# A change to a kernel

A Trainium2 kernel in raw Bass. Each change is traced through the code before it is run; then its result is given, and at the end why.

## The inputs

The reference program's inputs, by name, type and shape:

~~~text
x: float32 [64, 128, 256]
adj: int32 [64, 128, 128]
L0_gnn_ln1_g: float32 [256]
L0_gnn_ln1_b: float32 [256]
L0_gnn_ln2_g: float32 [256]
L0_gnn_ln2_b: float32 [256]
L0_gnn_wq: float32 [256, 256]
L0_gnn_bq: float32 [256]
L0_gnn_wk: float32 [256, 256]
L0_gnn_bk: float32 [256]
L0_gnn_wv: float32 [256, 256]
L0_gnn_bv: float32 [256]
L0_gnn_wo: float32 [256, 256]
L0_gnn_bo: float32 [256]
L0_gnn_w1: float32 [256, 1024]
L0_gnn_b1: float32 [1024]
L0_gnn_w2: float32 [1024, 256]
L0_gnn_b2: float32 [256]
L1_gnn_Wq: float32 [256, 256]
L1_gnn_Wk: float32 [256, 256]
L1_gnn_Wv: float32 [256, 256]
L1_gnn_Wo: float32 [256, 256]
L1_gnn_bo: float32 [256]
L1_gnn_gamma: float32 [256]
L1_gnn_beta: float32 [256]
~~~

## The kernel

This version passes the check below. Parts that the changes do not touch are left out, as marked.

~~~python
import concourse.bass as bass
from concourse import mybir
from contextlib import ExitStack
GRAPHS, NODES, D = 64, 128, 256
HEADS = 8
HD = D // HEADS
HIDDEN = 4 * D
PER = 4
GROUPS = GRAPHS // PER + 1
TOK = PER * NODES
KT = D // 128
HT = HIDDEN // 128
HPT = 128 // HD
# ... lines 14 to 20 left out
def size(g):
    return 2 if isinstance(g, int) and g in (0, GROUPS - 1) else PER
def pairs(g):
    return range(size(g) // 2)
def graph0(g):
    return 0 if isinstance(g, int) and g == 0 else PER * g - 2
def pair0(g):
    return 0 if isinstance(g, int) and g == 0 else 2 * g - 1
def ln0(g):
    return 0 if isinstance(g, int) and g == 0 else 13 * g - 6
def ln_end(g):
    return ln0(g) + 3 * size(g) + 1
def is_last(g):
    return isinstance(g, int) and g == GROUPS - 1
def toks(g):
    return slice(0, NODES * size(g))
def of_pair(q):
    return slice(2 * q, 2 * q + 2)
def build(nc, x, adj, ln1_g, ln1_b, ln2_g, ln2_b, wq, bq, wk, bk, wv, bv, wo, bo, w1, b1, w2, b2,
# ... lines 40 to 42 left out
    def group_of(t, inner, g):
        if isinstance(g, int) and g == 0:
            return t[0:2].rearrange(f"b {inner} -> n b {inner[-1]}")
        if isinstance(g, int) and g == GROUPS - 1:
            return t[GRAPHS - 2:GRAPHS].rearrange(f"b {inner} -> n b {inner[-1]}")
        return t[2:GRAPHS - 2].rearrange(f"(g b) {inner} -> g n b {inner[-1]}", b=PER)[g - 1]
    with ExitStack() as ctx:
        def sb(name, shape, dt=f32):
# ... lines 51 to 87 left out
        p_s = sb("p_s", [128, HPT, 4, NODES])
        neg_max = sb("neg_max", [128, HPT, 4])
        psum = sb("psum", [128, HPT, 4])
        rsum = sb("rsum", [128, HPT, 4])
        pT = sb("pT", [128, HPT, 4, NODES])
# ... lines 93 to 101 left out
        vo = sb("vo", [128, PER, D])
        p1 = sb("p1", [128, PER, NODES])
# ... lines 104 to 108 left out
        own = {"x2": xs[:, 0:2, :], "y": xs[:, 2:4, :], "x2T_f": qT, "x2T": nxT, "tT": kT, "vo": x_bo,
               "p1": adj_s, "p1T": bias0}
        usual = {"x2": x2, "y": y, "x2T_f": x2T_f, "x2T": x2T, "tT": tT, "vo": vo, "p1": p1, "p1T": p1T}
        def home(n, g):
            return (own if is_last(g) else usual)[n]
# ... lines 114 to 117 left out
        raw = {"wk": x1[:, 0:KT, :], "wq": x1[:, KT:2 * KT, :], "wv": square(pen1[:, :, :]),
               "wq1": x2[:, 0:KT, :], "wk1": x2[:, KT:2 * KT, :],
               "wv1": square(p1[:, :, :]), "wo1": square(p1T[:, :, :])}
        raw["wo"] = kT[:, :, 2 * NODES:]
        w1_raw = (flat(x2T_f[:, :, :]), flat(tT[:, :, :]))
        w2_raw = (y[:, :, :], vo[:, :, :])
        l1_T = {"wq1": x1_b2[:, 0:KT, :], "wk1": x1_b2[:, KT:2 * KT, :], "wv1": x2[:, 0:KT, :]}
        bv_cols = x1[:, KT, :].rearrange("p (t n) -> p t n", t=KT)
        lns = {n: dict(stats=sb(f"stats{n}", [128, PER, 6]), mv=sb(f"mv{n}", [128, PER, 2]),
                       ve=sb(f"ve{n}", [128, PER]), rstd=sb(f"rstd{n}", [128, PER])) for n in (1, 2, 3, 4)}
        def ln_of(n, g):
            return lns[4 if n == 3 and is_last(g) else n]
        bank = [ctx.enter_context(nc.psum_tensor(f"bank{i}", [128, 512], f32)) for i in range(8)]
        av_bank, wo_bank = 0, 1
        up_bank = (4, 5, 6, 7)
# ... lines 133 to 144 stand in the diff
        w_load = {n: sem(f"{n}_load") for n in ("wk", "wq", "wv", "wo", "w1", "w2", "l1")}
        vec_load, row_load, bo_load = sem("vec_load"), sem("row_load"), sem("bo_load")
        x0_load, x_load = sem("x0_load"), sem("x_load")
        adj_load = sem("adj_load")
# ... lines 149 to 165 left out
        act_k, act_q, act_v = sem("act_k"), sem("act_q"), sem("act_v")
        act_p, act_pT = sem("act_p"), sem("act_pT")
# ... lines 168 to 171 left out
        act_t, act_vo = sem("act_t"), sem("act_vo")
        act_p1, act_p1T = sem("act_p1"), sem("act_p1T")
        ln_dve = {n: sem(f"ln{n}_dve") for n in (1, 2, 3)}
# ... lines 175 to 181 left out
        dve_t, dve_vo = sem("dve_t"), sem("dve_vo")
        dve_s1, dve_r1 = sem("dve_s1"), sem("dve_r1")
        dve_y = sem("dve_y")
# ... lines 185 to 196 left out
        def _(sp):
            def load_x(g):
                if not (isinstance(g, int) and g <= 1):
                    sp.wait_ge(ln_dve[1], ln0(g))
# ... lines 201 to 235 left out
            with sp.Fori(4, GROUPS - 1) as g:
# ... lines 237 to 239 left out
            load_adj(GROUPS - 1)
            load_x(GROUPS - 1)
            for g in range(GROUPS - 4, GROUPS - 2):
                store(g)
            sp.wait_ge(dve_out, PER)
            sp.dma_start(group_of(out, "n d", GROUPS - 2), y[:, :, :]).then_inc(out_store, 16)
            for b in range(2):
                sp.wait_ge(dve_out, PER + b + 1)
                sp.dma_start(out[GRAPHS - 2 + b], home("y", GROUPS - 1)[:, b, :]).then_inc(out_store, 16)
            sp.wait_ge(out_store, 16 * (GROUPS + 1))
        @block.tensor
        def _(pe):
# ... lines 252 to 316 left out
            def norm_transpose(g):
                if isinstance(g, int) and g == 1:
                    pe.wait_ge(act_v, 1)
                    pe.wait_ge(dve_shift, 8)
                pe.wait_ge(ln_dve[1], ln_end(g))
# ... lines 322 to 325 left out
            def project_k(g, m):
                if isinstance(g, int) and g <= 2:
# ... lines 328 to 330 left out
                    elif g == 2:
                        pe.wait_ge(dve_lo, SPLIT["vo1"])
                if m == 1 and not (isinstance(g, int) and g <= 1):
                    pe.wait_ge(act_v, pair0(g) + 1)
# ... lines 335 to 338 left out
            def project_q(g, m, B=False):
                if m == 0:
                    pe.wait_ge(act_k, 2 * g + 1)
                elif B:
# ... lines 343 to 353 left out
                                   t == 0, t == KT - 1)
                last.then_inc(pe_v, 1)
            def scores(g, q):
                if q == 0:
# ... lines 358 to 363 stand in the diff
                    b, t = 2 * q + place // 2, place % 2
                    for r in range(HPT):
                        part = slice(HD * r, HD * r + HD)
                        last = mm(bank[r][:, nodes(place)], qT[part, t, nodes(b)], kT[part, t, nodes(b)],
                                  start=True, stop=True, tile_position=(HD * r, 0))
                last.then_inc(pe_s, 1)
            def p_transpose(g, q):
                for r in range(HPT):
                    pe.wait_ge(dve_p, 4 * (pair0(g) + q) + r + 1)
# ... lines 373 to 379 stand in the diff
                for place in range(4):
                    b, t = 2 * q + place // 2, place % 2
                    for r in range(HPT):
                        last = mm(bank[av_bank][HD * r:HD * r + HD, nodes(place)], v[:, b, HPT * t + r, :],
                                  pT[:, r, place, :], start=True, stop=True, tile_position=(0, HD * r))
                last.then_inc(pe_av, 1)
            def out_project(g, q):
                if isinstance(g, int) and g == 0:
                    pe.wait_ge(dve_wo, 1)
                pe.wait_ge(dve_attn, pair0(g) + q + 1)
                for b in range(2):
                    for t in range(KT):
                        last = mm3(bank[wo_bank][:, row(b)], both(avT, ALL, 2 * b + t), both(wo_p, ALL, t),
# ... lines 393 to 398 stand in the diff
                    pe.wait_ge(act_t, g)
                pe.wait_ge(ln_dve[2], ln_end(g))
                for t in range(KT):
                    for b in range(size(g)):
                        last = tr(bank[at("n2", g)[t]][:, nodes(b)], nx[:, b, 128 * t:128 * t + 128], ident[:, :])
                    last.then_inc(pe_n2T, 1)
            def mlp_up(g, j, A):
                if j == 0:
                    pe.wait_ge(dve_n2T, 2 * g + 2)
# ... lines 408 to 421 stand in the diff
                    last = mm3(bank[at("up", g)[j % 4]][:, toks(g)], both(w1_p, ALL, t, nodes(j)), both(n2T, ALL, t, toks(g)),
                               t == 0, t == KT - 1)
                last.then_inc(pe_up, 1)
            def mlp_down(g, q):
                if q == 0:
                    pe.wait_ge(dve_h, HT * g + 5)
                for b in (2 * q, 2 * q + 1):
                    for j in range(HT):
                        if b == 0:
                            pe.wait_ge(dve_h, HT * g + j + 1)
                        last = mm3(bank[at("down", g)[q]][:, row(b)], both(hT, ALL, j, nodes(b)), both(w2_p, ALL, j),
                                   j == 0, j == HT - 1)
                last.then_inc(pe_down, 1)
            def x2_transpose(g):
                pe.wait_ge(dve_x2, pair0(g) + size(g) // 2)
                for t in range(KT):
                    for b in range(size(g)):
                        last = tr(bank[at("x2", g)[t]][:, nodes(b)], home("x2", g)[:, b, 128 * t:128 * t + 128], ident[:, :])
                    last.then_inc(pe_x2T, 1)
            def t_project(g):
                pe.wait_ge(dve_x2T, 2 * g + 2)
                for m in range(KT):
                    for t in range(KT):
                        last = mm3(bank[at("t", g)[m]][:, toks(g)], both(qk1_p, ALL, t, nodes(m)),
                                   both(home("x2T", g), ALL, t, toks(g)),
                                   t == 0, t == KT - 1)
                    last.then_inc(pe_t, 1)
            def scores1(g, P):
# ... lines 450 to 453 left out
                for b in range(size(g)):
                    for t in range(KT):
                        last = mm(bank[at("s1", g)][:, nodes(b)], home("tT", g)[:, t, nodes(b)], home("x2T_f", g)[:, t, nodes(b)],
                                  start=(t == 0), stop=(t == KT - 1))
                last.then_inc(pe_s1, 1)
            def vo_project(g, q, A):
                if isinstance(g, int) and g == 0:
                    pe.wait_ge(dve_lo, SPLIT["vo1"])
                if A:
                    pe.wait_ge(dve_n2T, 2 * g + 3 + q)
                for b in (2 * q, 2 * q + 1):
                    for t in range(KT):
# ... lines 466 to 487 stand in the diff
                    pe.wait_ge(dve_lo, SPLIT["w1"])
                for j in range(4):
                    if first and j == 3:
                        pe.wait_ge(dve_lo, SPLIT["qk1"])
# ... lines 492 to 501 stand in the diff
                    mlp_up(gb, 6, A)
                if A:
                    out_project(ga, 0)
                if B:
                    mlp_up(gb, 7, A)
                if A2:
# ... lines 508 to 516 left out
                if A2:
# ... lines 518 to 520 left out
                if A2:
                    attend(ga, 1)
# ... lines 523 to 526 left out
                if A2:
# ... lines 528 to 535 left out
                if A:
                    n2_transpose(ga, P, B)
                if B:
                    scores1(gb, P)
                if P:
                    scores(gp, 0)
# ... lines 542 to 560 stand in the diff
                mlp_up(gb, 7, True)
                mlp_down(gb, 0)
                n2_transpose(ga, False, False)
                mlp_down(gb, 1)
                for j in range(4):
                    mlp_up(ga, j, False)
                x2_transpose(gb)
                for j in range(4, HT):
                    mlp_up(ga, j, False)
                t_project(gb)
                scores1(gb, False)
                vo_project(gb, 0, False)
                mlp_down(ga, 0)
                p1_transpose(gb)
                x2_transpose(ga)
                vo_project(gb, 1, False)
                t_project(ga)
                attend1(gb)
                scores1(ga, False)
                vo_project(ga, 0, False)
                p1_transpose(ga)
                attend1(ga)
# ... lines 583 to 605 left out
            attend(0, 0)
# ... lines 607 to 610 left out
            n2_transpose(0, False, False)
            project_q(1, 0)
            project_q(1, 1)
            scores(1, 0)
# ... lines 615 to 626 stand in the diff
            for n, src, k in vectors[:4]:
                act.dma_start(vec_rows[first_col[n]:first_col[n] + k, :], src.rearrange("(t p) -> t p", p=128)).then_inc(vec_load, 16)
            def identity(dst, src, **kw):
                return run(dst, src, ACT.Identity, **kw)
            def high(n, w, gain=None):
                act.wait_ge(w_load[n], 16)
                for t in range(KT):
                    last = run(w[0][:, t, :], raw[n][:, t, :], ACT.Copy, scale=gain[:, t:t + 1])
# ... lines 635 to 657 left out
            def k_copy(g, t):
                act.wait_ge(pe_k, 2 * g + t + 1)
                if t == 0:
                    act.wait_ge(pe_s, pair0(g))
# ... lines 662 to 665 left out
            def v_copy(g, q):
                act.wait_ge(pe_v, pair0(g) + q + 1)
                act.wait_ge(pe_av, pair0(g) - 1 if q == 0 and not (isinstance(g, int) and g < 2) else pair0(g))
                identity(v[:, of_pair(q), :, :],
                         bank[v_bank[q]][:, :].rearrange("p (b h d) -> p b h d", b=2, h=HEADS)).then_inc(act_v, 1)
            def exps(g, q, r):
                act.wait_ge(dve_s, 4 * (pair0(g) + q) + r + 1)
                for place in range(4):
                    last = run(bank[r][:, NODES * place:NODES * place + NODES], p_s[:, r, place, :], ACT.Exp, scale=-1.0,
                               bias=neg_max[:, r, place:place + 1], accum_out=psum[:, r, place:place + 1])
                last.then_inc(act_p, 1)
            def pT_copy(g, q, r):
                act.wait_ge(pe_pT, 4 * (pair0(g) + q) + r + 1)
                run(pT[:, r, :, :], bank[r][:, :].rearrange("p (h n) -> p h n", h=4), ACT.Identity).then_inc(act_pT, 1)
# ... lines 680 to 682 left out
            def attn_high(g, q):
                act.wait_ge(pe_av, pair0(g) + q + 1)
                act.wait_ge(pe_wo, pair0(g) + q)
                identity(avT[0][:, :, :], bank[av_bank][:, :].rearrange("p (h n) -> p h n", h=4)).then_inc(act_attn, 1)
            def n2T_copy(g):
                for t in range(KT):
                    act.wait_ge(pe_n2T, 2 * g + t + 1)
                    identity(n2T[0][:, t, toks(g)], bank[at("n2", g)[t]][:, toks(g)]).then_inc(act_n2T, 1)
            def gelu(g, j):
                act.wait_ge(pe_up, HT * g + j + 1)
                h = bank[at("up", g)[j % 4]][:, toks(g)]
                run(h, h, ACT.Gelu, bias=cols["b1"][:, j:j + 1]).then_inc(act_h, 1)
                act.wait_ge(act_h, HT * g + j + 1)
                act.wait_ge(pe_down, pair0(g))
                identity(hT[0][:, j, toks(g)], h).then_inc(act_h_hi, 1)
            def x2T_copy(g):
                for t in range(KT):
                    act.wait_ge(pe_x2T, 2 * g + t + 1)
                    identity(home("x2T_f", g)[:, t, toks(g)], bank[at("x2", g)[t]][:, toks(g)]).then_inc(act_x2T, 1)
            def x2T_high(g):
                for t in range(KT):
                    act.wait_ge(act_x2T, 2 * g + t + 1)
                    identity(home("x2T", g)[0][:, t, toks(g)], home("x2T_f", g)[:, t, toks(g)]).then_inc(act_x2T_hi, 1)
            def t_copy(g):
                act.wait_ge(pe_t, 2 * g + 1)
                run(home("tT", g)[:, 0, toks(g)], bank[at("t", g)[0]][:, toks(g)], ACT.Identity).then_inc(act_t, 1)
            def exps1(g):
                act.wait_ge(dve_s1, g + 1)
                act.wait_ge(dve_r1, g)
                for b in range(size(g)):
                    p = home("p1", g)[:, b, :]
                    run(p, p, ACT.Exp, scale=-1.0, bias=neg_max1[:, b:b + 1],
                        accum_out=sum1[:, b:b + 1]).then_inc(act_p1, 1)
            def vo_copy(g, q=0):
                act.wait_ge(pe_vo, pair0(g) + q + 1)
                run(home("vo", g)[:, of_pair(q), :], bank[at("vo", g)[q]][:, :].rearrange("p (b d) -> p b d", b=2), ACT.Identity).then_inc(act_vo, 1)
            def p1T_copy(g):
# ... lines 720 to 727 stand in the diff
                    gelu(gb, 0)
                    gelu(gb, 1)
# ... lines 730 to 735 stand in the diff
                if A:
                    attn_high(ga, 0)
                if B:
                    for j in range(5, HT):
                        gelu(gb, j)
                    run(probe[:, :], minus_half[:, 0:1], ACT.Exp)
                if isinstance(gb, int) and gb == 0:
                    layer1_high(1)
                if A2:
                    for r in range(HPT):
                        exps(ga, 1, r)
                if P:
                    nxT_copy(gp)
                if A2:
# ... lines 750 to 753 left out
                if A2:
# ... lines 755 to 761 left out
                if B:
                    t_copy(gb)
                if P:
                    q_copy(gp, 0)
# ... lines 766 to 790 stand in the diff
                for j in range(5, HT):
                    gelu(gb, j)
                n2T_copy(ga)
                for j in range(4):
                    gelu(ga, j)
                x2T_copy(gb)
                x2T_high(gb)
                for j in range(4, HT):
                    gelu(ga, j)
                t_copy(gb)
                run(probe[:, :], minus_half[:, 0:1], ACT.Exp)
                exps1(gb)
                p1T_copy(gb)
                x2T_copy(ga)
                x2T_high(ga)
                vo_copy(gb, 1)
                t_copy(ga)
                exps1(ga)
                vo_copy(ga)
                p1T_copy(ga)
# ... lines 811 to 824 left out
            exps(0, 0, 0)
            v_copy(0, 0)
            for r in range(1, HPT):
                exps(0, 0, r)
# ... lines 829 to 841 left out
            exps(1, 0, 0)
            exps(1, 0, 1)
            v_copy(1, 0)
            v_copy(1, 1)
# ... lines 846 to 857 stand in the diff
            V.memset(minus_half[:, :], -0.5).then_inc(dve_half, 1)
            def low(dst, src, hi, gain=None):
                if gain is None:
                    return V.tensor_tensor(dst, src, hi.bitcast(f32), ALU.subtract)
                return V.scalar_tensor_tensor(out=dst, in0=src, scalar=gain, in1=hi.bitcast(f32),
                                              op0=ALU.mult, op1=ALU.subtract)
            def shifts_kq():
                dve.wait_ge(pe_shift, 1)
                V.tensor_tensor(cols["bk"], bank[2][:, 0:KT], cols["bk"], ALU.add).then_inc(dve_shift, 1)
                V.tensor_tensor(cols["bq"], bank[2][:, KT:2 * KT], cols["bq"], ALU.add).then_inc(dve_shift, 1)
                dve.wait_ge(dve_shift, 3)
                V.tensor_scalar(cols["bq"], cols["bq"], SCALE0, None, ALU.mult).then_inc(dve_shift, 1)
            def shift_v():
                dve.wait_ge(pe_shift, 2)
                V.tensor_tensor(cols["bv"], bank[5][:, 0:KT], cols["bv"], ALU.add).then_inc(dve_shift, 1)
                dve.wait_ge(dve_shift, 5)
                dve.wait_ge(dve_lo, SPLIT["wq"])
                V.tensor_copy(bv_cols, cols["bv"][:, :, None].to_broadcast([128, KT, 128])).then_inc(dve_shift, 1)
            def shift_bo():
                dve.wait_ge(pe_shift, 3)
                dve.wait_ge(bo_load, 16)
                V.tensor_tensor(rows["bo"][:, :], bank[4][:, 0:D], rows["bo"][:, :], ALU.add).then_inc(dve_shift, 1)
            def shifts_up():
                dve.wait_ge(pe_shift, 4)
                V.tensor_tensor(cols["b1"], bank[7][:, 0:HT], cols["b1"], ALU.add).then_inc(dve_shift, 1)
            def low_weight(n, w, gain):
                dve.wait_ge(act_hi, SPLIT[n])
                for t in range(KT):
                    last = low(w[1][:, t, :], raw[n][:, t, :], w[0][:, t, :], gain[:, t:t + 1])
# ... lines 887 to 897 left out
            def l1_copy(i, n):
                dve.wait_ge(pe_l1, 1 + i)
                V.tensor_copy(l1_T[n], bank[l1_bank[i]][:, :].rearrange("p (c d) -> p c d", c=KT)).then_inc(dve_l1, 1)
# ... lines 901 to 904 left out
            def sums(n, g, src, graphs):
                for b in graphs:
                    V.bn_stats(ln_of(n, g)["stats"][:, b, :], src[:, b, :]).then_inc(ln_dve[n], 1)
            def moments(n, g):
                t, s, k = ln_of(n, g), ln_dve[n], size(g)
                dve.wait_ge(s, ln0(g) + k)
                dve.sem_inc(stand_dve, 1)
                for b in range(k):
                    V.bn_aggr(t["mv"][:, b, :], t["stats"][:, b, :]).then_inc(s, 1)
                dve.wait_ge(s, ln0(g) + 2 * k)
                dve.wait_ge(ln_pool[n], g)
                V.tensor_scalar(t["ve"][:, 0:k], t["mv"][:, 0:k, 1], EPS, None, ALU.add).then_inc(s, 1)
            def normed(n, g, src, dst):
                t, s = ln_of(n, g), ln_dve[n]
                dve.wait_ge(ln_pool[n], g + 1)
                dve.sem_inc(stand_dve, 1)
                for b in range(size(g)):
                    V.tensor_scalar(dst[:, b, :], src[:, b, :], t["mv"][:, b, 0:1], t["rstd"][:, b:b + 1],
                                    ALU.subtract, ALU.mult).then_inc(s, 1)
            def x_of(g):
                return x_bo if isinstance(g, int) and g == 0 else xs
            def sums1(g):
                if isinstance(g, int) and g == 0:
# ... lines 928 to 931 left out
            def norm1(g):
                if not (isinstance(g, int) and g < 2):
# ... lines 934 to 939 left out
            def biased(g, q, r):
                dve.wait_ge(pe_s, pair0(g) + q + 1)
                if q == 0 and r == 0:
                    dve.wait_ge(pool_bias, g + 1)
                dve.sem_inc(stand_dve, 1)
                for place in range(4):
                    last = V.tensor_tensor_reduce(
                        p_s[:, r, place, :], bank[r][:, NODES * place:NODES * place + NODES],
                        bias0[:, 2 * q + place // 2, :], -1.0, -3.0 * MASKED, ALU.add, ALU.min, neg_max[:, r, place:place + 1])
                last.then_inc(dve_s, 1)
            def divided(g, q, r):
                count = 4 * (pair0(g) + q) + r + 1
                dve.wait_ge(act_p, count)
                V.reciprocal(rsum[:, r, :], psum[:, r, :]).then_inc(dve_r, 1)
                dve.wait_ge(dve_r, count)
                V.tensor_tensor(p_s[:, r, :, :], bank[r][:, :].rearrange("p (h n) -> p h n", h=4),
                                rsum[:, r, :, None].to_broadcast([128, 4, NODES]), ALU.mult).then_inc(dve_p, 1)
            def pT_copy(g, q, r):
                dve.wait_ge(pe_pT, 4 * (pair0(g) + q) + r + 1)
                V.tensor_copy(pT[:, r, :, :], bank[r][:, :].rearrange("p (h n) -> p h n", h=4)).then_inc(dve_pT, 1)
# ... lines 960 to 962 left out
            def attn_low(g, q):
                dve.wait_ge(act_attn, pair0(g) + q + 1)
                low(avT[1][:, :, :], bank[av_bank][:, :].rearrange("p (h n) -> p h n", h=4),
                    avT[0][:, :, :]).then_inc(dve_attn, 1)
            def residual1(g, q, B):
                dve.wait_ge(pe_wo, pair0(g) + q + 1)
# ... lines 969 to 972 left out
                V.tensor_tensor(x1[:, of_pair(q), :], bank[wo_bank][:, :].rearrange("p (b d) -> p b d", b=2),
                                x_bo[:, of_pair(q), :], ALU.add).then_inc(dve_x1, 1)
            def sums2(g, q):
                dve.wait_ge(dve_x1, pair0(g) + q + 1)
# ... lines 977 to 980 left out
            def n2T_low(g):
                for t in range(KT):
                    dve.wait_ge(act_n2T, 2 * g + t + 1)
                    low(n2T[1][:, t, toks(g)], bank[at("n2", g)[t]][:, toks(g)], n2T[0][:, t, toks(g)]).then_inc(dve_n2T, 1)
            def h_low(g, j):
                dve.wait_ge(act_h_hi, HT * g + j + 1)
                low(hT[1][:, j, toks(g)], bank[at("up", g)[j % 4]][:, toks(g)], hT[0][:, j, toks(g)]).then_inc(dve_h, 1)
            def residual2(g, q):
                dve.wait_ge(pe_down, pair0(g) + q + 1)
                if q == 0:
                    dve.wait_ge(pool_x1b, g + 1)
                    if not is_last(g):
                        dve.wait_ge(dve_y, graph0(g))
                V.tensor_tensor(home("x2", g)[:, of_pair(q), :], bank[at("down", g)[q]][:, :].rearrange("p (b d) -> p b d", b=2),
                                x1_b2[:, of_pair(q), :], ALU.add).then_inc(dve_x2, 1)
            def x2T_low(g):
                for t in range(KT):
                    dve.wait_ge(act_x2T_hi, 2 * g + t + 1)
                    x_p = home("x2T", g)
                    low(x_p[1][:, t, toks(g)], bank[at("x2", g)[t]][:, toks(g)], x_p[0][:, t, toks(g)]).then_inc(dve_x2T, 1)
            def t_copy(g):
                dve.wait_ge(pe_t, 2 * g + 2)
                V.tensor_copy(home("tT", g)[:, 1, toks(g)], bank[at("t", g)[1]][:, toks(g)]).then_inc(dve_t, 1)
            def biased1(g):
# ... lines 1005 to 1007 left out
                for b in range(size(g)):
                    last = V.tensor_tensor_reduce(home("p1", g)[:, b, :], bank[at("s1", g)][:, NODES * b:NODES * b + NODES],
                                                  pen1[:, b, :], -1.0, -3.0 * MASKED, ALU.add, ALU.min, neg_max1[:, b:b + 1])
# ... lines 1011 to 1017 stand in the diff
            def residual3(g, q):
                if q == 0:
                    dve.wait_ge(dve_r1, g + 1)
                    dve.wait_ge(pool_x2b, g + 1)
                    if not is_last(g):
                        dve.wait_ge(out_store, 16 * g)
                dve.wait_ge(pe_av1, pair0(g) + q + 1)
                for b in (2 * q, 2 * q + 1):
                    V.scalar_tensor_tensor(out=home("y", g)[:, b, :], in0=bank[at("av1", g)[q]][:, D * (b % 2):D * (b % 2) + D],
                                           scalar=rsum1[:, b:b + 1], in1=home("x2", g)[:, b, :],
                                           op0=ALU.mult, op1=ALU.add).then_inc(dve_y, 1)
            def sums3(g):
                dve.wait_ge(dve_y, graph0(g) + size(g))
                dve.sem_inc(stand_dve, 1)
                sums(3, g, home("y", g), range(size(g)))
            def norm3(g):
                normed(3, g, home("y", g), home("y", g))
            def gained3(g):
                o, t = home("y", g), ln_of(3, g)
                dve.wait_ge(ln_dve[3], ln0(g) + 2 * size(g))
                dve.wait_ge(row_load, ROWS_ALL)
                for b in range(size(g)):
                    V.scalar_tensor_tensor(out=o[:, b, :], in0=o[:, b, :], scalar=t["mv"][:, b, 0:1], in1=rows["gamma"][:, :],
                                           op0=ALU.subtract, op1=ALU.mult).then_inc(ln_dve[3], 1)
            def shifted3(g):
                o, t = home("y", g), ln_of(3, g)
                dve.wait_ge(ln_pool[3], g + 1)
                dve.wait_ge(ln_dve[3], ln_end(g))
                for b in range(size(g)):
                    V.scalar_tensor_tensor(out=o[:, b, :], in0=o[:, b, :], scalar=t["rstd"][:, b:b + 1], in1=rows["beta"][:, :],
                                           op0=ALU.mult, op1=ALU.add).then_inc(dve_out, 1)
# ... lines 1049 to 1066 stand in the diff
                if A:
# ... lines 1068 to 1077 stand in the diff
                    for j in range(4, HT):
                        h_low(gb, j)
                if A2:
                    biased(ga, 1, 0)
                if P:
                    norm1(gp)
                if A:
                    sums2(ga, 0)
                    if not A2:
                        moments(2, ga)
                if A2:
                    biased(ga, 1, 1)
                    biased(ga, 1, 2)
                    biased(ga, 1, 3)
                    if isinstance(gb, int) and gb == 0:
                        l1_low(1, "vo1", vo1_p, 1.0)
                    divided(ga, 1, 0)
                if B:
                    residual2(gb, 0)
                if A2:
                    divided(ga, 1, 1)
                    divided(ga, 1, 2)
                    divided(ga, 1, 3)
                if P:
                    nxT_low(gp)
                if B and size(gb) > 2:
                    residual2(gb, 1)
# ... lines 1105 to 1122 stand in the diff
                    biased1(gb)
                if P:
# ... lines 1125 to 1156 stand in the diff
                moments(2, ga)
                h_low(gb, 5)
                h_low(gb, 6)
                h_low(gb, 7)
# ... lines 1161 to 1167 stand in the diff
                for j in range(4, HT):
                    h_low(ga, j)
                t_copy(gb)
                biased1(gb)
                vo_copy(gb, 0)
                inverse_sums1(gb)
# ... lines 1174 to 1176 left out
                for q in pairs(gb):
                    residual3(gb, q)
                biased1(ga)
                sums3(gb)
                inverse_sums1(ga)
                moments(3, gb)
                gained3(gb)
                residual3(ga, 0)
                sums3(ga)
                moments(3, ga)
# ... lines 1187 to 1190 left out
            moments(1, 0)
            dve.wait_ge(pe_cols, 1)
            V.tensor_copy(vec_cols[:, :], bank[4][:, 0:COLS]).then_inc(dve_cols, 1)
            dve.wait_ge(dve_cols, 1)
            V.tensor_scalar(ln1_gs[:, :], cols["ln1_g"], SCALE0, None, ALU.mult).then_inc(dve_shift, 1)
# ... lines 1196 to 1202 left out
            moments(1, 1)
            biased(0, 0, 0)
            shift_v()
            for r in range(1, HPT):
                biased(0, 0, r)
# ... lines 1208 to 1210 left out
            divided(0, 0, 0)
            shifts_up()
            divided(0, 0, 1)
            divided(0, 0, 2)
            divided(0, 0, 3)
# ... lines 1216 to 1223 left out
            moments(2, 0)
# ... lines 1225 to 1227 left out
            for r in range(HPT):
                biased(1, 0, r)
            divided(1, 0, 0)
            low_w2(0)
            divided(1, 0, 1)
            divided(1, 0, 2)
            low_w2(1)
            divided(1, 0, 3)
            l1_low(0, "qk1", qk1_p, SCALE1)
            turn(2, 1, 0, None)
            turn(3, 2, 1, 0)
            with dve.Fori(3, GROUPS - 2) as g:
                turn(g + 1, g, g - 1, g - 2)
            turn(GROUPS - 1, GROUPS - 2, GROUPS - 3, GROUPS - 4)
            last_turn(GROUPS - 1, GROUPS - 2, GROUPS - 3)
        @block.gpsimd
        def _(pool):
# ... lines 1245 to 1251 left out
            def rstd(n, g):
                k = size(g)
                pool.wait_ge(ln_dve[n], ln0(g) + 2 * k + 1)
                t = ln_of(n, g)
                P.tensor_tensor(t["rstd"][:, 0:k], t["ve"][:, 0:k], minus_half[:, 0:k], ALU.pow).then_inc(ln_pool[n], 1)
# ... lines 1257 to 1273 left out
            def bias(g):
                k = size(g)
                pool.wait_ge(dve_s, 4 * pair0(g))
# ... lines 1277 to 1279 left out
            def mask1(g):
                k = size(g)
                pool.wait_ge(dve_s1, g)
# ... lines 1283 to 1291 left out
            def first_x_plus_bo():
                pool.wait_ge(ln_dve[1], ln_end(0))
                pool.wait_ge(dve_shift, 7)
                P.tensor_tensor(x_bo[:, 0:2, :], x_bo[:, 0:2, :], row_of("bo", 2), ALU.add).then_inc(pool_xbo, 1)
            def x_plus_bo(g):
                k = size(g)
                pool.wait_ge(x_load, 16 * g)
                pool.wait_ge(dve_x1, pair0(g))
                P.tensor_tensor(x_bo[:, 0:k, :], xs[:, 0:k, :], row_of("bo", k), ALU.add).then_inc(pool_xbo, 1)
            def x1_plus_b2(g):
                k = size(g)
                pool.wait_ge(dve_x1, pair0(g) + k // 2)
                if isinstance(g, int) and g == 0:
                    pool.wait_ge(row_load, ROWS_ALL)
                    pool.wait_ge(pe_l1_mm, 1)
                else:
                    pool.wait_ge(dve_x2, pair0(g))
                P.tensor_tensor(x1_b2[:, 0:k, :], x1[:, 0:k, :], row_of("b2", k), ALU.add).then_inc(pool_x1b, 1)
            def x2_plus_bo(g):
                k = size(g)
                pool.wait_ge(pe_x2T, 2 * g + 2)
                x = home("x2", g)
                P.tensor_tensor(x[:, 0:k, :], x[:, 0:k, :], row_of("bo1", k), ALU.add).then_inc(pool_x2b, 1)
            def gain(g, graphs):
                pool.wait_ge(ln_dve[3], ln_end(g) - size(g) + graphs)
                o = home("y", g)
                P.tensor_tensor(o[:, 0:graphs, :], o[:, 0:graphs, :], row_of("gamma", graphs), ALU.mult).then_inc(pool_out, 1)
            def offset(g, graphs):
                pool.wait_ge(pool_out, 2 * g + 1)
                o = home("y", g)
# ... lines 1322 to 1339 stand in the diff
                    rstd(2, ga)
# ... lines 1341 to 1358 stand in the diff
                x2_plus_bo(ga)
                rstd(3, gb)
                rstd(3, ga)
            rstd(1, 0)
# ... lines 1363 to 1366 left out
            rstd(1, 1)
            pool.wait_ge(ln_dve[1], ln_end(1))
# ... lines 1369 to 1372 left out
            rstd(2, 0)
            pool.wait_ge(ln_dve[2], ln_end(0))
# ... lines 1375 to 1378 left out
            turn(2, 1, 0, None)
            turn(3, 2, 1, 0)
            with pool.Fori(3, GROUPS - 2) as g:
                turn(g + 1, g, g - 1, g - 2)
            turn(GROUPS - 1, GROUPS - 2, GROUPS - 3, GROUPS - 4)
            last_turn(GROUPS - 1, GROUPS - 2, GROUPS - 3)
# ... lines 1385 to 1403 left out
~~~

## The check

Each version is built for the chip and then run in the instruction-level simulator with its race detector on. The run must end, and the outputs must be finite and agree with the reference within bounds. A version can fail by a data race, a semaphore race, a deadlock, NaN or inf, wrong values, a read of memory that it has not written, or a refusal by the build. The simulator fills memory that was never written with NaN and refuses most reads of bytes that still belong to an earlier tile.

## Change 1, to the kernel above

~~~diff
--- before.py
+++ after.py
@@ -133,12 +133,16 @@
         down_bank = (4, 5)
         nx_bank, k_bank, q_bank, v_bank = (6, 7), (5, 6), (5, 4), (6, 5)
         x2_bank, t_bank, s1_bank, vo_bank = (7, 4), (7, 4), 5, (6, 7)
-        p1_bank, av1_bank, n2_bank = 4, (6, 7), (6, 7)
+        p1_bank, av1_bank, n2_bank = 0, (2, 3), (6, 7)
         usual_banks = dict(up=up_bank, down=down_bank, n2=n2_bank, x2=x2_bank, t=t_bank, s1=s1_bank, vo=vo_bank,
                            p1=p1_bank, av1=av1_bank)
         own_banks = dict(up=(0, 1, 2, 3), down=(0,), n2=(2, 3), x2=(2, 3), t=(2, 3), s1=1, vo=(0,), p1=3, av1=(2,))
         l1_bank, l1_mm_bank = (5, 4, 5), (7, 5)
         def at(n, g):
+            if n == "p1" and isinstance(g, int) and g == GROUPS - 2:
+                return 4
+            if n == "av1" and isinstance(g, int) and g == GROUPS - 2:
+                return (6, 7)
             if n == "n2" and isinstance(g, int) and g == 0:
                 return own_banks["n2"]
             return (own_banks if is_last(g) else usual_banks)[n]
@@ -358,6 +362,8 @@
                     pe.wait_ge(act_k, 2 * g + 2)
                     pe.wait_ge(act_q, 2 * g + 2)
                 pe.wait_ge(dve_x1, pair0(g) + q)
+                if q == 1 and not (isinstance(g, int) and g == 1):
+                    pe.wait_ge(dve_y, graph0(g - 1))
                 if isinstance(g, int) and g == 1:
                     pe.wait_ge(dve_n2T, 2)
                 for place in range(4):
@@ -373,7 +379,9 @@
                     for place in range(4):
                         last = tr(bank[r][:, nodes(place)], p_s[:, r, place, :], ident[:, :])
                     last.then_inc(pe_pT, 1)
-            def attend(g, q):
+            def attend(g, q, gc=None):
+                if gc is not None:
+                    pe.wait_ge(act_p1T, gc + 1)
                 pe.wait_ge(act_pT, 2 * (pair0(g) + q) + 2)
                 pe.wait_ge(dve_pT, 2 * (pair0(g) + q) + 2)
                 pe.wait_ge(act_v, pair0(g) + q + 1)
@@ -393,6 +401,8 @@
                                    t == 0, t == KT - 1)
                 last.then_inc(pe_wo, 1)
             def n2_transpose(g, P, B):
+                if is_last(g):
+                    pe.wait_ge(dve_y, graph0(g - 1))
                 if P:
                     pe.wait_ge(act_k, 2 * g + 4)
                 if B:
@@ -408,14 +418,14 @@
                 if is_last(g):
                     if j >= 4:
                         pe.wait_ge(dve_h, HT * g + j - 3)
-                elif j == 0:
-                    pe.wait_ge(act_p1T, g)
                 elif j == 1 and A:
                     pe.wait_ge(act_v, pair0(g + 1) + size(g + 1) // 2)
+                    if isinstance(g, int) and g == GROUPS - 2:
+                        pe.wait_ge(dve_s1, g)
                 elif j == 2:
-                    pe.wait_ge(dve_y, graph0(g) - 2 if not isinstance(g, int) or g > 1 else graph0(g))
+                    pe.wait_ge(dve_vo, pair0(g) - 1 if not isinstance(g, int) or g > 1 else pair0(g))
                 elif j == 3:
-                    pe.wait_ge(dve_y, graph0(g))
+                    pe.wait_ge(dve_vo, pair0(g))
                 elif j >= 4:
                     pe.wait_ge(dve_h, HT * g + j - 3)
                 for t in range(KT):
@@ -466,22 +476,28 @@
                         last = mm3(bank[at("vo", g)[q]][:, row(b)], both(home("x2T", g), ALL, t, nodes(b)), both(vo1_p, ALL, t),
                                    t == 0, t == KT - 1)
                 last.then_inc(pe_vo, 1)
-            def p1_transpose(g):
+            def p1_transpose(g, ga=None):
+                if ga is not None:
+                    pe.wait_ge(act_pT, 2 * pair0(ga) + 1)
                 pe.wait_ge(act_p1, graph0(g) + size(g))
                 for b in range(size(g)):
                     last = tr(bank[at("p1", g)][:, nodes(b)], home("p1", g)[:, b, :], ident[:, :])
                 last.then_inc(pe_p1T, 1)
             def attend1(g):
                 pe.wait_ge(act_p1T, g + 1)
-                pe.wait_ge(act_vo, g + 1)
-                if size(g) > 2:
-                    pe.wait_ge(dve_vo, g)
+                if is_last(g):
+                    pe.wait_ge(act_vo, 2)
+                elif isinstance(g, int) and g == GROUPS - 2:
+                    pe.wait_ge(act_vo, 1)
+                    pe.wait_ge(dve_vo, pair0(g) + 1)
+                else:
+                    pe.wait_ge(dve_vo, pair0(g + 1))
                 for q in pairs(g):
                     for b in (2 * q, 2 * q + 1):
                         last = mm(bank[at("av1", g)[q]][:, row(b)], home("p1T", g)[:, b, :], home("vo", g)[:, b, :], start=True, stop=True)
                     last.then_inc(pe_av1, 1)
-            def turn(gp, ga, gb):
-                P, A, B = gp is not None, ga is not None, gb is not None
+            def turn(gp, ga, gb, gc):
+                P, A, B, C = gp is not None, ga is not None, gb is not None, gc is not None
                 A2 = A and size(ga) > 2
                 first = isinstance(gb, int) and gb == 0
                 if first:
@@ -492,10 +508,14 @@
                     mlp_up(gb, j, A)
                 if A:
                     p_transpose(ga, 0)
+                if C:
+                    p1_transpose(gc, ga)
                 if B:
                     mlp_up(gb, 4, A)
                 if A:
-                    attend(ga, 0)
+                    attend(ga, 0, gc)
+                if C:
+                    attend1(gc)
                 if B:
                     mlp_up(gb, 5, A)
                 if B:
@@ -542,19 +562,18 @@
                 if B:
                     for q in pairs(gb):
                         vo_project(gb, q, A)
-                    p1_transpose(gb)
                 if P and size(gp) > 2:
                     if B:
                         pe.wait_ge(dve_s1, gb + 1)
                     project_v(gp, 1)
-                if B:
-                    attend1(gb)
-            def last_turn(ga, gb):
+            def last_turn(ga, gb, gc):
                 for j in range(4):
                     mlp_up(gb, j, True)
                 p_transpose(ga, 0)
+                p1_transpose(gc, ga)
                 mlp_up(gb, 4, True)
-                attend(ga, 0)
+                attend(ga, 0, gc)
+                attend1(gc)
                 mlp_up(gb, 5, True)
                 mlp_up(gb, 6, True)
                 out_project(ga, 0)
@@ -615,12 +634,12 @@
             project_v(1, 0)
             project_v(1, 1)
             l1_product(0)
-            turn(2, 1, 0)
-            turn(3, 2, 1)
+            turn(2, 1, 0, None)
+            turn(3, 2, 1, 0)
             with pe.Fori(3, GROUPS - 2) as g:
-                turn(g + 1, g, g - 1)
-            turn(GROUPS - 1, GROUPS - 2, GROUPS - 3)
-            last_turn(GROUPS - 1, GROUPS - 2)
+                turn(g + 1, g, g - 1, g - 2)
+            turn(GROUPS - 1, GROUPS - 2, GROUPS - 3, GROUPS - 4)
+            last_turn(GROUPS - 1, GROUPS - 2, GROUPS - 3)
         @block.scalar
         def _(act):
             run = nc.scalar.activation
@@ -720,8 +739,8 @@
                 act.wait_ge(pe_p1T, g + 1)
                 run(home("p1T", g)[:, 0:size(g), :], bank[at("p1", g)][:, toks(g)].rearrange("p (b n) -> p b n", b=size(g)),
                     ACT.Identity).then_inc(act_p1T, 1)
-            def turn(gp, ga, gb):
-                P, A, B = gp is not None, ga is not None, gb is not None
+            def turn(gp, ga, gb, gc):
+                P, A, B, C = gp is not None, ga is not None, gb is not None, gc is not None
                 A2 = A and size(ga) > 2
                 if B:
                     run(probe[:, :], minus_half[:, 0:1], ACT.Gelu)
@@ -730,6 +749,8 @@
                 if A:
                     pT_copy(ga, 0, 0)
                     pT_copy(ga, 0, 2)
+                if C:
+                    p1T_copy(gc)
                 if B:
                     for j in range(2, 5):
                         gelu(gb, j)
@@ -766,25 +787,22 @@
                     q_copy(gp, 1)
                 if A:
                     n2T_copy(ga)
-                if B:
-                    exps1(gb)
                 if P:
                     exps(gp, 0, 0)
-                if B:
-                    vo_copy(gb)
-                    p1T_copy(gb)
-                if P:
                     exps(gp, 0, 1)
+                    exps(gp, 0, 2)
                     if size(gp) > 2:
                         v_copy(gp, 1)
-                    exps(gp, 0, 2)
                     exps(gp, 0, 3)
-            def last_turn(ga, gb):
+                if B:
+                    exps1(gb)
+            def last_turn(ga, gb, gc):
                 run(probe[:, :], minus_half[:, 0:1], ACT.Gelu)
                 gelu(gb, 0)
                 gelu(gb, 1)
                 pT_copy(ga, 0, 0)
                 pT_copy(ga, 0, 2)
+                p1T_copy(gc)
                 for j in range(2, 5):
                     gelu(gb, j)
                 attn_high(ga, 0)
@@ -846,12 +864,12 @@
             exps(1, 0, 2)
             exps(1, 0, 3)
             layer1_high(0)
-            turn(2, 1, 0)
-            turn(3, 2, 1)
+            turn(2, 1, 0, None)
+            turn(3, 2, 1, 0)
             with act.Fori(3, GROUPS - 2) as g:
-                turn(g + 1, g, g - 1)
-            turn(GROUPS - 1, GROUPS - 2, GROUPS - 3)
-            last_turn(GROUPS - 1, GROUPS - 2)
+                turn(g + 1, g, g - 1, g - 2)
+            turn(GROUPS - 1, GROUPS - 2, GROUPS - 3, GROUPS - 4)
+            last_turn(GROUPS - 1, GROUPS - 2, GROUPS - 3)
         @block.vector
         def _(dve):
             V = nc.vector
@@ -1011,7 +1029,7 @@
                 last.then_inc(dve_s1, 1)
             def vo_copy(g, q=1):
                 dve.wait_ge(pe_vo, pair0(g) + q + 1)
-                V.tensor_copy(vo[:, of_pair(q), :], bank[at("vo", g)[q]][:, :].rearrange("p (b d) -> p b d", b=2)).then_inc(dve_vo, 1)
+                V.tensor_copy(home("vo", g)[:, of_pair(q), :], bank[at("vo", g)[q]][:, :].rearrange("p (b d) -> p b d", b=2)).then_inc(dve_vo, 1)
             def inverse_sums1(g):
                 dve.wait_ge(act_p1, graph0(g) + size(g))
                 V.reciprocal(rsum1[:, 0:size(g)], sum1[:, 0:size(g)]).then_inc(dve_r1, 1)
@@ -1049,18 +1067,13 @@
             def turn(gp, ga, gb, gc):
                 P, A, B, C = gp is not None, ga is not None, gb is not None, gc is not None
                 A2 = A and size(ga) > 2
-                if C:
-                    sums3(gc)
                 if B:
                     h_low(gb, 0)
                 if A:
                     pT_copy(ga, 0, 1)
                     pT_copy(ga, 0, 3)
-                if C:
-                    moments(3, gc)
                 if B:
                     h_low(gb, 1)
-                if B:
                     h_low(gb, 2)
                 if P:
                     sums1(gp)
@@ -1068,10 +1081,12 @@
                     attn_low(ga, 0)
                 if B:
                     h_low(gb, 3)
+                if C:
+                    inverse_sums1(gc)
+                    for q in pairs(gc):
+                        residual3(gc, q)
                 if P:
                     moments(1, gp)
-                if C:
-                    norm3(gc)
                 if A:
                     residual1(ga, 0, B)
                 if B:
@@ -1105,18 +1120,23 @@
                 if A2:
                     pT_copy(ga, 1, 1)
                     pT_copy(ga, 1, 3)
+                if C:
+                    sums3(gc)
+                    moments(3, gc)
+                if A2:
                     attn_low(ga, 1)
                 if B:
                     x2T_low(gb)
                 if A2:
                     residual1(ga, 1, B)
-                if A2:
                     sums2(ga, 1)
                     moments(2, ga)
                 if A and B:
                     norm2(ga)
                 if B:
                     t_copy(gb)
+                if C:
+                    norm3(gc)
                 if A:
                     n2T_low(ga)
                 if B:
@@ -1125,32 +1145,25 @@
                     biased(gp, 0, 0)
                     biased(gp, 0, 1)
                     biased(gp, 0, 2)
-                if B and size(gb) > 2:
-                    vo_copy(gb)
-                if P:
-                    biased(gp, 0, 3)
-                if B:
-                    inverse_sums1(gb)
-                if P:
-                    divided(gp, 0, 0)
                 if B:
                     for q in pairs(gb):
-                        residual3(gb, q)
-                if P:
-                    divided(gp, 0, 1)
-                    divided(gp, 0, 2)
-                    divided(gp, 0, 3)
+                        vo_copy(gb, q)
+                if P:
+                    for r in range(3, HPT):
+                        biased(gp, 0, r)
+                    for r in range(HPT):
+                        divided(gp, 0, r)
             def last_turn(ga, gb, gc):
-                sums3(gc)
                 h_low(gb, 0)
                 pT_copy(ga, 0, 1)
                 pT_copy(ga, 0, 3)
-                moments(3, gc)
                 h_low(gb, 1)
                 h_low(gb, 2)
                 attn_low(ga, 0)
                 h_low(gb, 3)
-                norm3(gc)
+                inverse_sums1(gc)
+                for q in pairs(gc):
+                    residual3(gc, q)
                 residual1(ga, 0, True)
                 h_low(gb, 4)
                 sums2(ga, 0)
@@ -1161,7 +1174,10 @@
                 norm2(ga)
                 residual2(gb, 0)
                 n2T_low(ga)
+                sums3(gc)
+                moments(3, gc)
                 residual2(gb, 1)
+                norm3(gc)
                 for j in range(4):
                     h_low(ga, j)
                 x2T_low(gb)
@@ -1322,18 +1338,14 @@
                 P.tensor_tensor(o[:, 0:graphs, :], o[:, 0:graphs, :], row_of("beta", graphs), ALU.add).then_inc(pool_out, 1)
             def turn(gp, ga, gb, gc):
                 P, A, B, C = gp is not None, ga is not None, gb is not None, gc is not None
-                if C:
-                    rstd(3, gc)
                 if P:
                     rstd(1, gp)
                     pool.wait_ge(ln_dve[1], ln_end(gp))
-                if C:
-                    gain(gc, size(gc))
-                    offset(gc, size(gc))
-                if P:
                     adjacency(gp)
                     edges(gp)
                     bias(gp)
+                if C:
+                    rstd(3, gc)
                 if B:
                     x2_plus_bo(gb)
                 if A and B:
@@ -1341,18 +1353,21 @@
                     pool.wait_ge(ln_dve[2], ln_end(ga))
                 if P:
                     x_plus_bo(gp)
+                if C:
+                    gain(gc, size(gc))
+                    offset(gc, size(gc))
                 if A:
                     x1_plus_b2(ga)
                     mask1(ga)
                 if P:
                     move_up(gp)
             def last_turn(ga, gb, gc):
+                rstd(2, ga)
+                pool.wait_ge(ln_dve[2], ln_end(ga))
                 rstd(3, gc)
                 pool.wait_ge(ln_dve[3], ln_end(gc))
                 gain(gc, size(gc))
                 offset(gc, size(gc))
-                rstd(2, ga)
-                pool.wait_ge(ln_dve[2], ln_end(ga))
                 x1_plus_b2(ga)
                 x2_plus_bo(gb)
                 mask1(ga)
~~~

### Trace

**Step 1. Hunks in order.**
- Banks: `p1_bank` 4→0, `av1_bank` (6,7)→(2,3). `at` keeps 4 and (6,7) for group 15 (GROUPS = 17).
- `scores`: q==1 waits `dve_y`. `attend` takes gc and waits `act_p1T`. `n2_transpose` of the last group waits `dve_y`.
- `mlp_up`: j=0 loses its `act_p1T` wait, j=1 gains `dve_s1` for group 15, and j=2,3 wait `dve_vo` instead of `dve_y`.
- `p1_transpose` waits `act_pT`; `attend1` gets new vo waits.
- PE turns: `p1_transpose` and `attend1` of a group move into the next turn (gc).
- ACT: `p1T_copy(gc)` moves, `vo_copy` leaves the ordinary turn, `exps1` goes last.
- DVE: in the ordinary turn it copies all vo pairs; `inverse_sums1`, `residual3`, `sums3`, `moments(3)` and `norm3` of gc move.
- Pool: `rstd(3)`, `gain` and `offset` move later.

**Step 2. Bank 0, middle turn gp=5, ga=4, gb=3, gc=2.** PE issues `p_transpose(4,0)` into banks 0..3, then `p1_transpose(2,4)` into bank 0. Could ACT still be reading bank 0? The wait is `act_pT >= 2*pair0(4)+1 = 15`. Seven earlier pairs give 14, and the 15th is `pT_copy(4,0,0)`, the bank 0 reader. `p1T_copy(2)` then reads bank 0, and `attend(4,0,2)` writes it only after `act_p1T >= 3`. With ga=2, gc=0 the first wait is 7, and three pairs give 6. Every use of bank 0 is separated by a semaphore.

**Step 3. Banks 2 and 3.** `attend1(2)` follows `attend(4,0,2)`, whose waits `act_pT >= 16` and `dve_pT >= 16` cover the copies of banks 2 and 3. `residual3(2,q)` reads them. The next writer is `scores(4,1)`, with `dve_y >= graph0(3) = 10`. Groups 0..2 hold 2+4+4 = 10 graphs, so the reads are finished. `scores(1,1)` is exempt, and its turn has gc None. `scores(2,1)` waits for 2, exactly group 0. In the last turn gc=14 and the next writer is `n2_transpose(16)` into (2,3): `dve_y >= graph0(15) = 58` = 2+14·4. No collision remains on these banks.

**Step 4. Bank 4 without the j=0 wait.** Does a reader survive from the previous turn? Its late users there are t[1] (DVE `t_copy`) and q[1] (ACT `q_copy(gp,1)`). `scores(gp,0)` waits `act_q >= 2*g+2` on PE before the turn ends, and `scores1` sits between t and the next turn. The exact wait between t[1] and q[1] is in left-out lines this change does not touch. p1 no longer uses bank 4 until group 15, where `p1_transpose(15)` waits for `act_p1`, after DVE has run `t_copy(15)` and `biased1(15)`.

**Step 5. Banks 5, 6, 7.** Bank 5: the `act_v` wait covers v pair 1, and `project_v(gp,1)` waited `dve_s1 >= gb+1`. When gp=16 has no second pair, the new `dve_s1 >= 15` for g=15 supplies the order. Bank 6: for g=3, `dve_vo >= pair0(3)-1 = 4`; groups 0,1 give 3, so the fourth is pair 0 of group 2. Bank 7 needs 5, its second pair. For g=1 both wait 1, the sole pair of group 0; n2 in bank 7 is covered by `dve_n2T >= 2*g+2 = 4` at j=0. For g=15: 28 and 29; groups 0..13 total 27. The counts match.

**Step 6. vo and its semaphores.** `attend1(2)` waits `dve_vo >= pair0(3) = 5`, all pairs through group 2. In the last turn DVE copies pair 0 of group 15 (count 30), and `attend1(15)` asks `dve_vo >= 30` and `act_vo >= 1`. ACT copies `vo_copy(15,1)` then `vo_copy(16)`, so `act_vo` reaches 2, the value group 16 asks. Overwriting vo: DVE `vo_copy(gb)` comes after `residual3(gc)`, which waited `pe_av1`; ACT's `vo_copy(15,1)` waits a `pe_vo` later in PE order than `attend1(14)`, and the Trainium skill (TensorE) says matmuls complete in program order. `home("vo", g)` equals vo for every group that DVE copies. The initial w2 bytes in vo are consumed by `low_w2` before the first turn.

**Step 7. Longer-lived p1, sum1, rsum1, x2.** `biased1(3)` overwrites p1 and neg_max1. DVE has by then passed `inverse_sums1(2)` (`act_p1 >= 10`) and `residual3(2)` (`pe_av1`), so both exp and transpose of group 2 are complete. `exps1(3)` overwrites sum1 only after `dve_r1 >= 3`. `residual2(3,0)` overwrites x2 after `residual3(2)` in DVE order, with `dve_y >= 10`; Pool's `x2_plus_bo(2)` was awaited by `residual3`. p1T is rewritten after `pe_p1T`, which follows the former `attend1` on PE.

**Step 8. Deadlock in the ordinary turn.** DVE reaches `inverse_sums1(gc)` after `h_low(gb,3)`. PE needs for `attend1(gc)`: `dve_h` 1 at j=4, the two DVE pT copies, ACT pT copies, `p1T_copy`. ACT's `p1T_copy` precedes `gelu(gb,2)` and needs only `p1_transpose`, already issued after `mlp_up(3)`. All are ahead of the waiting DVE point. Later, Pool runs `bias(gp)`, `rstd(3,gc)`, `x2_plus_bo(gb)`, `rstd(2,ga)`; DVE does `moments(3,gc)` before `norm2(ga)`, and `norm3` after it. Pool's `gain` follows. At the turn's end ACT's `v_copy(gp,1)` needs `project_v`, which needs `dve_s1 = gb+1`, issued by DVE before `biased(gp,0,0)`; `vo_copy` on DVE needs only `vo_project`. No cycle appears.

**Step 9. Last turn and stores.** Pool starts with `rstd(2,16)` and waits `norm2`; DVE runs `norm2(16)`, then `sums3(14)`, `moments(3,14)`, `residual2(15,1)`, `norm3(14)`. Pool's `rstd(3,14)` then serves `norm3`, and gain and offset precede `x1_plus_b2(16)`. `residual3(15)` waits `out_store >= 240`, stores 0..14, the last following Pool's offset. The next y overwrite in ordinary turns, `residual3(gc)`, waits `16*g`. The SP loop body is left out, but its printed tail, stores 13 and 14 after the load of 16, fits gc=13 in turn 16 and 14 in the last turn.

**Step 10. Aliased first weights.** p1T also holds raw wo1; its first write now comes one turn later, which only adds slack. ACT's `layer1_high(1)` precedes that in ACT order. y likewise is written later than before.

**Step 11. Weighing.** No fault was found on printed lines. The riskiest new access is `attend1` into banks 2 and 3 shared with scores, closed by `pe.wait_ge(dve_y, graph0(g - 1))` and, for the last group, the same wait in `n2_transpose`. Remaining doubt lies in left-out waits, such as one that might name `act_vo` or rely on the former order. The forecast is a pass.

Verdict before the run: it passes the check (chance of passing: 85 in 100).

### Result

The version passed the check. It also gave the right result on a Trainium2 chip.

## Why change 1 passed

A near version failed with a data race:

~~~text
PsumBankConflict: PSUM bank conflict (core 0): PE WRITE(bank5) and the earlier DVE READ(bank5) both use PSUM bank 5, partitions 0-31, and nothing orders them: the earlier instruction is DVE instruction #2445 and engine PE is only synchronized with DVE instructions through #2438.
[cut]
~~~

From that version to this one:

~~~diff
--- before.py
+++ after.py
@@ -421,4 +421,6 @@
                 elif j == 1 and A:
                     pe.wait_ge(act_v, pair0(g + 1) + size(g + 1) // 2)
+                    if isinstance(g, int) and g == GROUPS - 2:
+                        pe.wait_ge(dve_s1, g)
                 elif j == 2:
                     pe.wait_ge(dve_vo, pair0(g) - 1 if not isinstance(g, int) or g > 1 else pair0(g))
~~~

The easiest place to break was PSUM bank 5 at the start of `last_turn`. `mlp_up(15, 1, True)` writes bank 5, since `up_bank = (4, 5, 6, 7)`. `biased1(14)` reads the same bank through `s1_bank`.

In the kernel before the change, `j == 0` waited `act_p1T >= 15` for g = 15. That implied `p1T_copy(14)`, `p1_transpose(14)`, `exps1(14)` and, through `act.wait_ge(dve_s1, g + 1)`, `biased1(14)`. The change moves the p1 transpose one turn later and drops that wait.

Middle turns keep an order through `pe.wait_ge(dve_s1, gb + 1)` before `project_v(gp, 1)`. In `turn(16, 15, 14, 13)`, `size(gp)` is 2, so that branch is skipped. For g = 15 the added `pe.wait_ge(dve_s1, g)` asks for 15, which counts groups 0 to 14.

The near version lacks exactly this wait. Its message names a PE write and an earlier DVE read of bank 5, with PE synchronized only through #2438 while the read is #2445. The read is likely in `biased1(14)` and the write likely in `mlp_up(15, 1, True)`.

The rule is in the message and in the Trainium skill (PSUM): two engines on one bank and quadrant need a semaphore order.

The trace in hindsight. The forecast was right. Step 5 decided it: "when gp=16 has no second pair, the new `dve_s1 >= 15` for g=15 supplies the order". The near version's message confirms that this line is needed. Steps 2 and 3 closed the moved banks with counts that recompute: 15, 7, 10 and 58.

Step 4 left the wait between t[1] and q[1] to unprinted lines, and step 9 left the SP loop body there. Step 11 doubted unprinted waits that might name `act_vo`; the pass shows that none of these broke this version. Step 11 ranked banks 2 and 3 as riskiest, while the run available concerns bank 5; dropping the `dve_y` waits is not run.

To carry over. When a stage moves to a later turn and its wait is dropped, list every bank reader which that wait covered indirectly. Then check the turn where a shorter group skips the branch that holds the substitute wait.
